# A change to a kernel

A Trainium2 kernel in raw Bass. Each change is traced through the code before it is run; then its result is given, and at the end why.

## The inputs

From the reference program:

~~~python
kernel_name = 'mk_adj_preln_d4_adj_r2_b0b21a'
~~~

The reference program's inputs, by name, type and shape:

~~~text
x: float32 [32, 256, 256]
adj: int32 [256, 256]
L0_gnn_W: float32 [256, 512]
L0_gnn_b: float32 [256]
L1_gnn_W: float32 [256, 256]
L1_gnn_a_src: float32 [256]
L1_gnn_a_dst: float32 [256]
L2_gnn_Wq: float32 [256, 256]
L2_gnn_bq: float32 [256]
L2_gnn_Wk: float32 [256, 256]
L2_gnn_bk: float32 [256]
L2_gnn_Wv: float32 [256, 256]
L2_gnn_bv: float32 [256]
L2_gnn_Wo: float32 [256, 256]
L2_gnn_bo: float32 [256]
L3_gnn_W_heads: float32 [4, 256, 256]
L3_gnn_a_heads: float32 [4, 512]
L3_gnn_W_out: float32 [1024, 256]
L3_gnn_a_out: float32 [512]
L3_gnn_w1: float32 [256, 256]
L3_gnn_b1: float32 [256]
L3_gnn_w2: float32 [256, 256]
L3_gnn_b2: float32 [256]
L3_gnn_ln_gamma: float32 [256]
L3_gnn_ln_beta: float32 [256]
~~~

## The kernel

This version passes the check below. Parts that the changes do not touch are left out, as marked.

~~~python
import concourse.bass as bass
from concourse import mybir
from contextlib import ExitStack
def adj_preln_kernel(nc, x, adj, adj_t, L0_W_t, L0_b, L1_W, L1_a_src, L1_a_dst,
                     Wq_t, bq, Wk_t, bk, Wv_t, bv, Wo_t, bo,
                     W_heads, a_heads, W_out, a_out, w1, b1, w2, b2, gamma, beta, out):
    F32, F32R = mybir.dt.float32, mybir.dt.float32r
    F16, BF16, I32 = mybir.dt.float16, mybir.dt.bfloat16, mybir.dt.int32
    ALU, ACT, AX = mybir.AluOpType, mybir.ActivationFunctionType, mybir.AxisListType
    B, N, D = x.shape
    P = 128
    C = N // P
    assert N == D == 2 * P
    HQ = 8
    DH = D // HQ
    HG = W_heads.shape[0]
    SCALE = float(DH) ** -0.5
    BIG = 1.0e30
    EPS = 1e-5
    SLOPE = [0.2] + [0.01] * (HG + 1)
    GOUT = HG + 1
    WC = D + 2
    VC = 3 * DH + 1
    BANK = 512
    PARTS = ((0, 0), (0, 1), (1, 0))
    XB, XI, PT = 4, 2, 2
    ctx = ExitStack()
    with ctx:
        def sb(name, shape, dt=F32):
            return ctx.enter_context(nc.sbuf_tensor(name, shape, dt))
        def sem(name):
            return ctx.enter_context(nc.semaphore(name))
# ... lines 33 to 55 left out
        b1_c = sb("b1_c", [P, C])
        aout_b = sb("aout_b", [P, 2, D])
        ident = sb("ident", [P, P])
        pow_half = sb("pow_half", [P, C])
# ... lines 60 to 76 left out
        whs = [sb(f"whs{k}", [P, 2, C, D], F32R) for k in range(HG)]
        tb3 = [sb(f"tb3{k}", [P, C, N]) for k in range(2)]
        ea3 = [sb(f"ea3{k}", [P, C, N]) for k in range(2)]
        eb3 = sb("eb3", [P, C, N])
        pT3 = [sb(f"pT3{k}", [P, 2, C, N], F32R) for k in range(PT)]
        rb = sb("rb", [P, C, N])
# ... lines 83 to 88 left out
        def by_layer(name, shape):
            return [sb(f"{name}{g}", shape) for g in range(HG + 2)]
# ... lines 91 to 98 left out
        NORMS = range(5)
# ... lines 100 to 103 left out
        ps = ctx.enter_context(nc.psum_tensor("ps", [P, 8 * BANK], F32))
        BX1, BY1, BA, BB, BV, BJ, BX, BY = range(8)
        def bank(k):
            return ps[:, k * BANK:(k + 1) * BANK].rearrange("p (c n) -> p c n", c=2)
        def wh1_banks():
            return ps[:, BX1 * BANK:(BX1 + 2) * BANK].rearrange("p (c n) -> p c n", c=2)
        def f(t):
            return t.bitcast(F32)
        def wh_parts(g):
            return wp1 if g == 0 else whs[(g - 1) % HG]
        def as_heads(t):
            return t[:].rearrange("p c (h d) -> p c h d", h=HQ)
        def v_part(k):
            return v3[:, :, :, k * DH:(k + 1) * DH]
        def tb(g):
            return tb1 if g == 0 else tb3[g % 2]
        def ea(g):
            return ea1 if g == 0 else ea3[g % 2]
        def eb(g):
            return eb1 if g == 0 else eb3
        def pT(g):
            return pT1 if g == 0 else pT3[g % PT]
        def probs_bank(g):
            return BX if g else BX1
        def source_cols(g):
            return cols0[:] if g == 0 else cols3[:, :, g - 1] if g < GOUT else colso[:, 0, :]
        stored = [sem(f"stored{k}") for k in range(XB)]
        loaded = [sem(f"loaded{k}") for k in range(XI)]
        lent = [t[:] for t in (lg[0], lg[1], pb[0], pb[1], cx, rb, fu, ea3[0], ea3[1], eb3, tb3[0], tb3[1], tb1, ea1, eb1)]
        adj_i, adjt_i, adj_f, adjt_f, linked = lent[-5:]
        NST = len(lent)
        products = rb5, fu5
        def halves(w, k):
            return w[k * D:(k + 1) * D, :].rearrange("(c p) n -> p c n", p=P)
# ... lines 138 to 145 left out
        NU = len(units)
        avecs = [(L1_a_src, L1_a_dst)] + [(a_heads[h, 0:D], a_heads[h, D:2 * D]) for h in range(HG)]
        avec = [t[:] for t in xs[1:]]
        avec += [t.bitcast(F32).rearrange("p t c n -> p (t c n)").rearrange("p (k n) -> p k n", k=2) for t in pT16]
        assert len(avec) >= len(avecs) and NU <= 2 * NST
        stage = [lent[n % NST] for n in range(NU)]
        def bcast(v):
            return v.rearrange("(o n) -> o n", o=1).broadcast_to([P, v.shape[0]])
        def column(v):
            return v.rearrange("(c p) -> p c", p=P)
# ... lines 156 to 166 left out
        def all_staged(n):
            return 32 if n | 1 < NU else 16
        with nc.Block() as block:
            @block.sync
            def _(sp):
                def load(n):
                    if NST - 5 <= n < NST:
                        sp.wait_ge(adjacency_made, 1)
                    if n >= NST:
                        is_plain = units[n - NST][2] is None
                        sp.wait_ge(split_lo[is_plain],
                                   sum((g is None) == is_plain for _, _, g in units[:n - NST + 1]))
                    sp.dma_start(stage[n], units[n][0]).then_inc(staged[n // 2], 16)
                sp.dma_start(adj_i.bitcast(I32), adj.rearrange("(c p) n -> p c n", p=P)).then_inc(adj_in, 16)
                sp.dma_start(adjt_i.bitcast(I32), adj_t.rearrange("(c p) n -> p c n", p=P)).then_inc(adj_in, 16)
                for n in range(4):
                    load(n)
                sp.dma_start(aout_b[:, 0, :], bcast(a_out[0:D])).then_inc(vectors_in, 16)
                sp.dma_start(aout_b[:, 1, :], bcast(a_out[D:2 * D])).then_inc(vectors_in, 16)
                for k, (a, b) in enumerate(avecs):
                    sp.dma_start(avec[k][:, 0, :], bcast(a)).then_inc(vectors_in, 16)
# ... lines 188 to 217 left out
            def _(act):
                for n, (_, dst, _) in enumerate(units):
                    act.wait_ge(staged[n // 2], all_staged(n))
                    act.activation(dst[:, 0, :, 0:D], stage[n], ACT.Copy).then_inc(split_hi, 1)
            @block.vector
            def _(dve):
                step = 0
                def chain(ins):
                    nonlocal step
                    step += 1
                    ins.then_inc(made, 1)
                    dve.wait_ge(made, step)
                dve.wait_ge(adj_in, 32)
                dve.tensor_copy(adjt_f, adjt_i.bitcast(I32))
# ... lines 232 to 263 left out
        TE, SC, VE, PO, SY = range(5)
        HOP = ((0.0, 0.2, 0.2, 0.2, 0.2), (0.22, 0.15, 0.15, 0.17, 0.2), (0.25, 0.13, 0.13, 0.16, 0.2),
               (0.16, 0.07, 0.06, 0.1, 0.2), (2.5, 2.5, 2.5, 2.5, 0.0))
        def ago(name, k=0, batches=1):
            return name, k, batches
        def norm_chain(a, n, *src):
            a("stats", n, VE, 0.68, ago("rows", n) if n < 4 else ago("final"), *src)
            a("aggr", n, VE, 0.19, ("stats", n))
            a("var", n, VE, 0.11, ("aggr", n))
            a("inv_std", n, PO, 0.78, ("var", n))
        def transposed(a, t, *src):
            a("rows_T", t, TE, 0.44, *src)
            a("rows_hi", t, SC, 0.5, ("rows_T", t))
            a("rows_lo", t, VE, 0.6, ("rows_hi", t))
        def product(a, name, k, early, late):
            a(name + "_hi_part", k, TE, 0.93, *early)
            a(name, k, TE, 0.47, (name + "_hi_part", k), *late)
        def weights(a, g, tmin_after):
            a("wh_hi", g, SC, 0.5, ("wh", g) if 1 <= g <= HG else ("cols", g), ago("attend", g),
              ago("attend", GOUT) if g == 1 else None, ("attend", 1) if g == GOUT else None)
            a("wh_lo", g, VE, 0.6, ("wh_hi", g))
            a("tmin", g, VE, 0.69, ("spread", g), *tmin_after)
        def softmax(a, g):
            a("top", g, VE, 0.14, ("tmin", g), ("cols", 1 if 1 <= g <= HG else g))
            a("leaky_top", g, VE, 0.14, ("top", g))
            a("biases", g, VE, 0.2, ("leaky_top", g))
            for c in range(C):
                a("exps", C * g + c, SC, 0.8, ("biases", g),
                  ("larger", C * (g - 1) + c) if g > 1 else ago("larger", C * (GOUT if g else 0) + c),
                  ("probs_T", g - 2) if g > 2 else ago("probs_T", (0, HG + 1, HG)[g]))
                a("larger", C * g + c, VE, 0.36, ("exps", C * g + c))
            a("inv_sum", g, VE, 0.1, *(("larger", C * g + c) for c in range(C)))
            if g:
                a("scale", g, *((PO, 0.95) if g < GOUT else (SC, 0.8)), ("inv_sum", g))
        def attended(a, g, bank_free, out_free):
            a("probs_T", g, TE, 0.44, ("scale", g) if g else ("larger", C - 1), *bank_free)
            a("probs_hi", g, SC, 0.5, ("probs_T", g), ("attend", g - PT) if g > PT else ago("ffn2") if g else None)
            a("probs_lo", g, VE, 0.6, ("probs_hi", g))
            if 1 <= g <= HG:
                a("attend", g, TE, 1.4, ("probs_lo", g), ("wh_lo", g), *out_free)
            else:
                product(a, "attend", g, (("probs_hi", g), ("wh_lo", g)) + out_free, (("probs_lo", g),))
        def elu_of(a, g):
            a("elu_relu", g, SC, 0.53, ("attend", g))
            a("elu_exp", g, SC, 0.54, ("elu_relu", g))
            a("elu", g, VE, 0.6, ("elu_exp", g), *((("hid_lo", g - 1),) if 1 < g < GOUT else ()),
              ago("final") if g == GOUT else None)
        def layers_0_1(a):
            a("load", 0, SY, 0.05, ago("rows", 0, XI), ago("x_deg", 0, XI))
# ... lines 313 to 360 left out
                a("values", h, TE, 0.37, ("pT16_lo", h), ("gather", h // 2 - 1) if h % 2 == 0 else ("values", h - 1))
                if h % 2:
                    a("gather", h // 2, VE, 0.6, ("values", h), ("normal", h // 2 - 1))
                    a("normal", h // 2, VE, 0.27, ("gather", h // 2))
            transposed(a, TR_CTX, ("normal", HQ // 2 - 1))
            product(a, "wo", 0, (("rows_hi", TR_CTX),), (("rows_lo", TR_CTX),))
            a("x3", 0, VE, 0.6, ("wo", 0), ("x_bo", 0))
        def layer_3(a):
            norm_chain(a, 3, ("x3", 0))
            a("rows", 3, VE, 0.65, ("inv_std", 3), *(ago("exps", C * HG + c) for c in range(C)))
            a("x_beta", 0, PO, 1.37, ("rows", 3))
            transposed(a, TR_HEADS, ("rows", 3), ago("rows_lo", TR_OUT))
            a("s_cols", 0, TE, 1.0, ("rows_lo", TR_HEADS))
            a("cols", 1, VE, 0.12, ("s_cols", 0))
            for g in range(1, HG + 1):
                a("spread", g, TE, 0.7, ("s_cols", 0), ("tmin", g - 1) if g > 1 else ago("elu", GOUT))
                a("wh", g, TE, 1.4, ("wh_lo", g - 1) if g > 1 else ("cols", 1))
                weights(a, g, tuple(("exps", C * (g - 2) + c) if g > 2 else ago("exps", C * (GOUT if g == 1 else HG) + c)
                                    for c in range(C)))
                softmax(a, g)
                attended(a, g, (("wh_lo", HG), ("probs_lo", g - 1)), (("elu", g - 1), ("tmin", HG)))
                elu_of(a, g)
                a("hid_hi", g, SC, 0.54, ("elu", g), ("join", g - 2) if g > 2 else ago("join", HG - 2 + g))
                a("hid_lo", g, *((VE, 0.7) if g == HG else (PO, 1.25)), ("hid_hi", g))
                product(a, "join", g, (("hid_hi", g), ago("y")), (("hid_lo", g),))
            g = GOUT
            a("cols", g, VE, 1.4, ("join", HG))
            a("spread", g, TE, 0.45, ("cols", g))
            weights(a, g, tuple(("exps", C * (g - 2) + c) for c in range(C)))
            softmax(a, g)
            attended(a, g, (("tmin", g),), (("elu", HG),))
            elu_of(a, g)
        def ffn(a):
            transposed(a, TR_OUT, ("elu", GOUT))
            a("out_b2", 0, PO, 1.37, ("rows_T", TR_OUT))
            product(a, "ffn1", 0, (("rows_hi", TR_OUT),), (("rows_lo", TR_OUT),))
            a("f1_full", 0, SC, 0.75, ("ffn1", 0))
            a("f1_hi", 0, SC, 0.54, ("f1_full", 0))
            a("f1_lo", 0, VE, 0.7, ("f1_hi", 0))
            product(a, "ffn2", 0, (("f1_hi", 0),), (("f1_lo", 0),))
            a("y", 0, VE, 0.6, ("ffn2", 0), ("out_b2", 0))
            norm_chain(a, 4, ("y", 0))
            a("y_gamma", 0, VE, 0.8, ("aggr", 4))
            a("final", 0, VE, 0.8, ("y_gamma", 0), ("inv_std", 4), ("x_beta", 0))
            a("store", 0, SY, 0.05, ("final", 0))
        def arrange():
            batches = []
            for u in range(B):
                names = {}
                def a(name, k, engine, cost, *after):
                    names[name, k] = dict(step=(name, k, u), engine=engine, cost=cost, rest=0.0, ready=0.0, then=[],
                                          after=[p for p in after if p] + [(name, k - 1), ago(name, k)])
                for layer in (layers_0_1, layer_2, layer_3, ffn):
                    layer(a)
                batches.append(names)
            todo = [st for names in batches for st in names.values()]
            for u, names in enumerate(batches):
                for st in names.values():
                    before = [names[p] for p in st["after"] if len(p) == 2 and p in names]
                    before += [batches[u - p[2]][p[:2]] for p in st["after"] if len(p) == 3 and u >= p[2]]
                    st["missing"] = len(before)
                    for p in before:
                        p["then"].append(st)
            def hop(p, st):
                return 0.0 if p["step"][0] == st["step"][0] else HOP[p["engine"]][st["engine"]]
            missing = {st["step"]: st["missing"] for st in todo}
            line = [st for st in todo if not st["missing"]]
            for st in line:
                for n in st["then"]:
                    missing[n["step"]] -= 1
                    if not missing[n["step"]]:
                        line.append(n)
            assert len(line) == len(todo)
            for st in reversed(line):
                st["rest"] = st["cost"] + max([n["rest"] + hop(st, n) for n in st["then"]], default=0.0)
            free, order = [0.0] * 5, []
            ready = [st for st in todo if not st["missing"]]
            while ready:
                start, st = min(((max(free[st["engine"]], st["ready"]), st) for st in ready),
                                key=lambda of: (round(of[0] / GRAIN), -of[1]["rest"]))
                free[st["engine"]] = start + st["cost"]
                order.append(st["step"])
                ready.remove(st)
                if st["step"][0]=="final" and st["step"][2]%6==1: print("FINAL",st["step"],start)
                for n in st["then"]:
                    n["ready"] = max(n["ready"], start + st["cost"] + hop(st, n))
                    n["missing"] -= 1
                    if not n["missing"]:
                        ready.append(n)
            assert len(order) == len(todo)
            return order
        GRAIN = 0.4
        def of(u, k, n):
            return u * n + k + 1
        TR_CTX, TR_HEADS, TR_OUT = 3, 4, 5
        def row_of(n):
            return TR_HEADS if n == 3 else n
        def rows_bank(t):
            return (BX1, BX1, BA, BB, BX, BX)[t]
        def rows_src(t):
            return (tb1, tb1, cx, cx, tb3[0], fu5)[t]
        def rows_parts(t):
            return (hT1, hT1, hT2, hT2, hT3, hT5)[t]
        LN_TR = (0, 1, 2, TR_HEADS)
        def head(g, u):
            return u + 1 if g == 0 else of(u, g - 1, GOUT)
        def head_chunk(g, c, u):
            return C * (head(g, u) - 1) + c + 1
        def each(name, n):
            return [sem(f"{name}{k}") for k in range(n)]
        def gat(name):
            pair = each(name, 2)
            return lambda g: pair[min(g, 1)]
        rows_ready, rows_T, rows_hi, rows_lo = (each(n, 6) for n in ("rows_ready", "rows_T", "rows_hi", "rows_lo"))
        var_ready, rstd_ready = each("var_ready", 5), each("rstd_ready", 5)
        deg_ready, bo_ready, beta_ready = sem("deg_ready"), sem("bo_ready"), sem("beta_ready")
        mj_done, mi_done, mj_hi, mj_lo, amj_done = (sem(n) for n in ("mj_done", "mi_done", "mj_hi", "mj_lo", "amj_done"))
        x_own, x2_done, x3_done, x_final = sem("x_own"), sem("x2_done"), sem("x3_done"), sem("x_final")
        wh_done, cols_ready, wh_hi, wh_lo = gat("wh_done"), gat("cols_ready"), gat("wh_hi"), gat("wh_lo")
        s_cols_done, s_cols_ready = sem("s_cols_done"), sem("s_cols_ready")
        dbc_done, tmin_done, bias_ready, exp_done = gat("dbc_done"), gat("tmin_done"), gat("bias_ready"), gat("exp_done")
        larger_done, sum_ready, prob_ready = gat("larger_done"), sem("sum_ready"), sem("prob_ready")
        pT_done, pT_hi, pT_lo, pv_done = gat("pT_done"), gat("pT_hi"), gat("pT_lo"), gat("pv_done")
        elu_relu, elu_exp, elu_done = sem("elu_relu"), sem("elu_exp"), sem("elu_done")
        hid_hi, hid_lo, joined = sem("hid_hi"), sem("hid_lo"), sem("joined")
        v_done, q_done, k_done = sem("v_done"), sem("q_done"), sem("k_done")
        q_full, q_hi, q_lo = sem("q_full"), sem("q_hi"), sem("q_lo")
        k_full, k_hi, k_lo = sem("k_full"), sem("k_hi"), sem("k_lo")
        v_full, v_a, v_r, v_b, v_c = (sem(n) for n in ("v_full", "v_a", "v_r", "v_b", "v_c"))
        s_done, min_ready, p_done, p_turned = (sem(n) for n in ("s_done", "min_ready", "p_done", "p_turned"))
        pT16_hi, pT16_lo, o_done, o_used = (sem(n) for n in ("pT16_hi", "pT16_lo", "o_done", "o_used"))
        wo_done = sem("wo_done")
        f1_done, f1_full, f1_hi, f1_lo, f2_done = (sem(n) for n in ("f1_done", "f1_full", "f1_hi", "f1_lo", "f2_done"))
        ob_ready, y_done = sem("ob_ready"), sem("y_done")
        vstep = sem("vstep")
        def batch(t, b):
            return t[b].rearrange("(c p) d -> p c d", p=P)
        def run_steps(block, order):
            @block.sync
            def _(sp):
                def load(_, u):
                    if u >= XI:
                        sp.wait_ge(rows_ready[0], u - XI + 1)
                        sp.wait_ge(deg_ready, u - XI + 1)
                        sp.dma_start(xin[u % XI][:], batch(x, u)).then_inc(loaded[u % XI], 16)
                def store(_, u):
                    sp.wait_ge(x_final, u + 1)
                    sp.dma_start(batch(out, u), xs[u % XB][:]).then_inc(stored[u % XB], 16)
                program = dict(load=load, store=store)
                for name, k, u in order:
                    if name in program:
                        program[name](k, u)
                for k in range(XB):
                    sp.wait_ge(stored[k], 16 * (B // XB))
            @block.gpsimd
            def _(pool):
                def inverse_std(n, u):
                    pool.wait_ge(var_ready[n], u + 1)
                    pool.tensor_tensor(rstd[n][:], ve[n][:], pow_half[:], ALU.pow).then_inc(rstd_ready[n], 1)
                def x_deg(_, u):
                    if u >= XI:
                        pool.wait_ge(loaded[u % XI], 16 * (u // XI))
                    if u >= XB:
                        pool.wait_ge(stored[u % XB], 16 * (u // XB))
                    pool.tensor_tensor(xs[u % XB][:], xin[u % XI][:], degb[:], ALU.add).then_inc(deg_ready, 1)
                def scale(g, u):
                    if g >= GOUT:
                        return
                    pool.wait_ge(sum_ready, head(g, u))
                    for c in range(C):
                        last = pool.tensor_scalar(ea(g)[:, c, :], ea(g)[:, c, :], rs[g][:, c:c + 1], 1.0,
                                                  ALU.mult, ALU.mult)
                    last.then_inc(prob_ready, 1)
                def low_of_q(_, u):
                    pool.wait_ge(q_hi, u + 1)
                    pool.tensor_tensor(qp[:, 1], lg[1][:], f(qp[:, 0]), ALU.subtract).then_inc(q_lo, 1)
                def value_rest(_, u):
                    pool.wait_ge(v_a, u + 1)
                    pool.tensor_tensor(pb[0][:], lg[0][:], v_part(0), ALU.subtract).then_inc(v_r, 1)
                def value_third(_, u):
                    pool.wait_ge(v_b, u + 1)
                    pool.tensor_tensor(v_part(2), as_heads(pb[0]), v_part(1), ALU.subtract).then_inc(v_c, 1)
                def x_bo(_, u):
                    pool.wait_ge(rows_ready[2], u + 1)
                    pool.tensor_tensor(xs[u % XB][:], xs[u % XB][:], bo_nan[:], ALU.add).then_inc(bo_ready, 1)
                def x_beta(_, u):
                    pool.wait_ge(rows_ready[TR_HEADS], u + 1)
                    for c in range(C):
                        last = pool.tensor_tensor(xs[u % XB][:, c, :], xs[u % XB][:, c, :], beta_b[:], ALU.add)
                    last.then_inc(beta_ready, 1)
                def low_of_hidden(g, u):
                    if g == HG:
                        return
                    pool.wait_ge(hid_hi, of(u, g - 1, HG))
                    pool.tensor_tensor(hid[g % 2][:, 1], fu[:], f(hid[g % 2][:, 0]), ALU.subtract).then_inc(hid_lo, 1)
                def out_b2(_, u):
                    pool.wait_ge(rows_T[TR_OUT], u + 1)
                    for c in range(C):
                        last = pool.tensor_tensor(fu5[:, c, :], fu5[:, c, :], b2_b[:], ALU.add)
                    last.then_inc(ob_ready, 1)
# ... lines 561 to 566 left out
            def _(act):
                def high_of_rows(t, u):
                    act.wait_ge(rows_T[t], u + 1)
                    if t == 0 and u:
                        act.wait_ge(wh_done(0), u)
                    act.activation(rows_parts(t)[:, 0], bank(rows_bank(t)),
                                   ACT.Relu if t in LN_TR else ACT.Copy).then_inc(rows_hi[t], 1)
                def high_of_mj(_, u):
                    act.wait_ge(mj_done, u + 1)
                    act.activation(wp1[:, 0], bank(BY1), ACT.Copy).then_inc(mj_hi, 1)
                def high_of_weights(g, u):
# ... lines 578 to 581 left out
                    else:
                        act.wait_ge(cols_ready(g), u + 1)
                    if 1 <= g <= HG and u:
                        act.wait_ge(pv_done(g), head(GOUT if g == 1 else g, u - 1))
                    if g == GOUT:
                        act.wait_ge(pv_done(1), head(1, u))
                    src = wh1_banks()[:, :, 0:D] if g == 0 else bank(BX if g < GOUT else BJ)
                    act.activation(wh_parts(g)[:, 0], src, ACT.Copy).then_inc(wh_hi(g), 1)
                def exps(k, u):
# ... lines 591 to 594 left out
                    elif u:
                        act.wait_ge(larger_done(g), head_chunk(g and GOUT, c, u - 1))
                    if g > 2:
                        act.wait_ge(pT_done(g), head(g - 2, u))
# ... lines 599 to 603 left out
                def scale_last(g, u):
                    if g < GOUT:
                        return
                    act.wait_ge(sum_ready, head(g, u))
                    for c in range(C):
                        last = act.activation(ea(g)[:, c, :], ea(g)[:, c, :], ACT.Copy, scale=rs[g][:, c:c + 1])
                    last.then_inc(prob_ready, 1)
                def high_of_attention(g, u):
                    act.wait_ge(pT_done(g), head(g, u))
                    if g > PT:
                        act.wait_ge(pv_done(g), head(g - PT, u))
                    elif g % PT == HG % PT and g and u:
                        act.wait_ge(f2_done, u)
                    act.activation(pT(g)[:, 0], bank(probs_bank(g)), ACT.Copy).then_inc(pT_hi(g), 1)
                def relu_of_negated(g, u):
                    act.wait_ge(pv_done(g), head(g, u))
                    act.activation(rb[:], bank(BY), ACT.Relu, scale=-1.0).then_inc(elu_relu, 1)
                def elu_exponential(g, u):
                    act.wait_ge(elu_relu, head(g, u))
                    act.activation(rb[:], rb[:], ACT.Exp, scale=-1.0).then_inc(elu_exp, 1)
                def high_of_q(_, u):
                    act.wait_ge(q_full, u + 1)
                    act.activation(qp[:, 0], lg[1][:], ACT.Copy).then_inc(q_hi, 1)
                def whole_k(_, u):
                    act.wait_ge(k_done, u + 1)
                    for c in range(C):
                        act.activation(pb[1][:, c, :], bank(BA)[:, c, :], ACT.Identity,
                                       bias=bk_c[:, c:c + 1]).then_inc(k_full, 1)
                def high_of_k(_, u):
                    act.wait_ge(k_full, C * (u + 1))
                    act.activation(kp[:, 0], pb[1][:], ACT.Copy).then_inc(k_hi, 1)
                def value_first(_, u):
                    act.wait_ge(v_full, u + 1)
                    act.activation(v_part(0), as_heads(lg[0]), ACT.Copy).then_inc(v_a, 1)
                def value_second(_, u):
                    act.wait_ge(v_r, u + 1)
                    act.activation(v_part(1), as_heads(pb[0]), ACT.Copy).then_inc(v_b, 1)
                def softmax_exp(h, u):
                    act.wait_ge(min_ready, of(u, h, HQ))
                    if h == 0:
                        act.wait_ge(v_c, u + 1)
                    if h >= 2:
                        act.wait_ge(p_turned, of(u, h - 2, HQ))
                    for c in range(C):
                        last = act.activation(pb[h % 2][:, c, :], lg[h % 2][:, c, :], ACT.Exp,
                                              bias=hmin[h % 2][:, c:c + 1], scale=-1.0)
                    last.then_inc(p_done, 1)
                def high_of_turned(h, u):
                    act.wait_ge(p_turned, of(u, h, HQ))
                    if h >= 2:
                        act.wait_ge(o_done, of(u, h - 2, HQ))
                    act.activation(pT16[h % 2][:, 0], bank(BB), ACT.Copy).then_inc(pT16_hi, 1)
                def high_of_hidden(g, u):
                    act.wait_ge(elu_done, of(u, g - 1, HG))
                    if g > 2:
                        act.wait_ge(joined, of(u, g - 3, HG))
                    act.activation(hid[g % 2][:, 0], fu[:], ACT.Copy).then_inc(hid_hi, 1)
                def whole_ffn(_, u):
                    act.wait_ge(f1_done, u + 1)
                    for c in range(C):
                        act.activation(rb5[:, c, :], bank(BJ)[:, c, :], ACT.Relu,
                                       bias=b1_c[:, c:c + 1]).then_inc(f1_full, 1)
                def high_of_ffn(_, u):
                    act.wait_ge(f1_full, C * (u + 1))
                    act.activation(f1p[:, 0], rb5[:], ACT.Copy).then_inc(f1_hi, 1)
# ... lines 669 to 677 left out
            def _(pe):
                LEFT_FRESH = {False: ((0, 0), (0, 1)), True: ((1, 0),), None: PARTS}
                RIGHT_FRESH = {False: ((0, 0), (1, 0)), True: ((0, 1),), None: PARTS}
                def product(dst, lhs, rhs, terms, passes, low, opens=True, closes=True):
                    n = 0
                    for t in range(terms):
                        for a, b in passes[low]:
                            n += 1
                            last = pe.matmul(dst, lhs(a, t), rhs(b, t), start=(not low and opens and n == 1),
                                             stop=(low is not False and closes
                                                   and n == terms * len(passes[low])))
                    return last
                def blk(k):
                    return slice(k * P, (k + 1) * P)
                def one_bank(c, low):
                    return (low is None or c == 0), (low is None or c == C - 1)
                def rows_from(k, src, w, low):
                    for c in range(C):
                        last = product(bank(k)[:, c, :], lambda a, t: src[:, a, t, blk(c)],
                                       lambda b, t: w[:, b, t, :], C, LEFT_FRESH, low, *one_bank(c, low))
                    return last
                def columns_from(k, src, w, low, passes=RIGHT_FRESH):
                    for c in range(C):
                        last = product(bank(k)[:, c, :], lambda a, t: w[:, a, t, blk(c)],
                                       lambda b, t: src[:, b, t, :], C, passes, low, *one_bank(c, low))
                    return last
                def transpose_to(k, src):
                    for kc in range(C):
                        for c in range(C):
                            last = pe.transpose(bank(k)[:, kc, blk(c)], src[:, c, blk(kc)], ident[:])
                    return last
# ... lines 709 to 724 left out
                def layer0_neighbours(_, u, low):
                    if not low:
                        pe.wait_ge(rows_hi[0], u + 1)
                        if u:
                            pe.wait_ge(x2_done, u)
                        rows_from(BY1, hT1, w0[:, :, C:2 * C, :], low)
                    else:
                        pe.wait_ge(rows_lo[0], u + 1)
                        rows_from(BY1, hT1, w0[:, :, C:2 * C, :], low).then_inc(mj_done, 1)
                def layer0_own(_, u):
                    pe.wait_ge(rows_lo[0], u + 1)
                    rows_from(BX1, hT1, w0[:, :, 0:C, :], None).then_inc(mi_done, 1)
                def layer0_sum(_, u):
                    pe.wait_ge(mj_lo, u + 1)
                    columns_from(BY1, wp1, at, None).then_inc(amj_done, 1)
                def spread_targets(g, u, low):
                    if low:
                        pe.wait_ge(rows_lo[1], u + 1)
                    else:
                        pe.wait_ge(rows_hi[1], u + 1)
                    last = product(bank(BY1)[:, 0, :], lambda a, t: w1g[:, a, t, D + 1:WC].broadcast_to([P, P]),
                                   lambda b, t: hT1[:, b, t, :], C, RIGHT_FRESH, low)
                    if low:
                        last.then_inc(dbc_done(0), 1)
                def spread_head_targets(g, u):
                    pe.wait_ge(rows_lo[TR_HEADS], u + 1)
                    if g > 1:
                        pe.wait_ge(tmin_done(g), head(g - 1, u))
                    elif u:
                        pe.wait_ge(rows_ready[TR_OUT], u)
                    product(bank(BY)[:, 0, :],
                            lambda a, t: wh[:, a, C * (g - 1) + t, D + 1:WC].broadcast_to([P, P]),
                            lambda b, t: hT3[:, b, t, :], C, RIGHT_FRESH, None).then_inc(dbc_done(g), 1)
                def spread_output_targets(g, u):
                    pe.wait_ge(cols_ready(g), u + 1)
                    pe.wait_ge(pT_lo(g), head(HG, u))
                    for c in range(C):
                        last = pe.matmul(bank(BX)[:, 0, blk(c)], colso[:, 1, c:c + 1].broadcast_to([P, P]),
                                         ident[:], start=True, stop=True)
                    last.then_inc(dbc_done(g), 1)
                def first_weights(_, u):
                    pe.wait_ge(rows_lo[1], u + 1)
                    product(wh1_banks()[:, 0, 0:WC], lambda a, t: hT1[:, a, t, blk(0)],
                            lambda b, t: w1g[:, b, t, :], C, LEFT_FRESH, None)
                def second_weights(_, u):
                    pe.wait_ge(tmin_done(0), u + 1)
                    product(wh1_banks()[:, 1, 0:WC], lambda a, t: hT1[:, a, t, blk(1)],
                            lambda b, t: w1g[:, b, t, :], C, LEFT_FRESH, None).then_inc(wh_done(0), 1)
                def source_columns(_, u):
                    pe.wait_ge(rows_lo[TR_HEADS], u + 1)
                    for c in range(C):
                        last = product(bank(BX)[:, 0, c * HG:(c + 1) * HG], lambda a, t: hT3[:, a, t, blk(c)],
                                       lambda b, t: wh[:, b, t::C, D], C, LEFT_FRESH, None)
                    last.then_inc(s_cols_done, 1)
                def head_weights(g, u):
                    if g == 1:
                        pe.wait_ge(s_cols_ready, u + 1)
                    else:
                        pe.wait_ge(wh_lo(g), head(g - 1, u))
                    rows_from(BX, hT3, wh[:, :, C * (g - 1):C * g, 0:D], None).then_inc(wh_done(g), 1)
# ... lines 785 to 798 left out
                def attend_in_head(g, u):
                    pe.wait_ge(pT_lo(g), head(g, u))
                    pe.wait_ge(wh_lo(g), head(g, u))
                    if g == 1:
                        pe.wait_ge(tmin_done(g), head(HG, u))
                    else:
                        pe.wait_ge(elu_done, of(u, g - 2, HG))
                    columns_from(BY, pT(g), wh_parts(g), None).then_inc(pv_done(g), 1)
                def attend_in_rows(g, u, low):
                    if not low:
                        pe.wait_ge(pT_hi(g), head(g, u))
                        pe.wait_ge(wh_lo(g), head(g, u))
                        if g:
                            pe.wait_ge(elu_done, of(u, HG - 1, HG))
                    else:
                        pe.wait_ge(pT_lo(g), head(g, u))
                    last = rows_from(BY if g else BY1, pT(g), wh_parts(g), low)
                    if low:
                        last.then_inc(pv_done(g), 1)
                def join_head(g, u, low):
                    if not low:
                        pe.wait_ge(hid_hi, of(u, g - 1, HG))
                        if g == 1 and u:
                            pe.wait_ge(y_done, u)
                    else:
                        pe.wait_ge(hid_lo, of(u, g - 1, HG))
                    for c in range(C):
                        opens, closes = one_bank(c, low)
                        last = product(bank(BJ)[:, c, :], lambda a, t: hid[g % 2][:, a, t, blk(c)],
                                       lambda b, t: wout[:, b, C * (g - 1) + t, :], C, LEFT_FRESH, low,
                                       opens and g == 1, closes and g == HG)
                    if low:
                        last.then_inc(joined, 1)
                def value(_, u, low):
                    if not low:
                        pe.wait_ge(rows_hi[2], u + 1)
                        if u:
                            pe.wait_ge(o_used, of(u - 1, HQ // 2 - 1, HQ // 2))
                        rows_from(BV, hT2, wv, low)
                    else:
                        pe.wait_ge(rows_lo[2], u + 1)
                        rows_from(BV, hT2, wv, low).then_inc(v_done, 1)
                def query(_, u, low):
                    if not low:
                        pe.wait_ge(rows_hi[2], u + 1)
                        if u:
                            pe.wait_ge(rows_lo[TR_CTX], u)
                        columns_from(BB, hT2, wq, low)
                    else:
                        pe.wait_ge(rows_lo[2], u + 1)
                        columns_from(BB, hT2, wq, low).then_inc(q_done, 1)
                def key(_, u):
                    pe.wait_ge(rows_lo[2], u + 1)
                    columns_from(BA, hT2, wk, None).then_inc(k_done, 1)
# ... lines 853 to 864 left out
                def transpose_probs(h, u):
                    pe.wait_ge(p_done, of(u, h, HQ))
                    if h:
                        pe.wait_ge(pT16_lo, of(u, h - 1, HQ))
                    transpose_to(BB, pb[h % 2]).then_inc(p_turned, 1)
# ... lines 870 to 881 left out
                def context_out(_, u, low):
                    if not low:
                        pe.wait_ge(rows_hi[TR_CTX], u + 1)
                        rows_from(BA, hT2, wo, low)
                    else:
                        pe.wait_ge(rows_lo[TR_CTX], u + 1)
                        rows_from(BA, hT2, wo, low).then_inc(wo_done, 1)
                def ffn_in(_, u, low):
                    if not low:
                        pe.wait_ge(rows_hi[TR_OUT], u + 1)
                        columns_from(BJ, hT5, wf1, low)
                    else:
                        pe.wait_ge(rows_lo[TR_OUT], u + 1)
                        columns_from(BJ, hT5, wf1, low).then_inc(f1_done, 1)
                def ffn_out(_, u, low):
                    if not low:
                        pe.wait_ge(f1_hi, u + 1)
                        rows_from(BJ, f1p, wf2, low)
                    else:
                        pe.wait_ge(f1_lo, u + 1)
                        rows_from(BJ, f1p, wf2, low).then_inc(f2_done, 1)
                program = dict(rows_T=transpose_rows, mi=layer0_own, amj=layer0_sum, wh_first=first_weights,
                               s_cols=source_columns, probs_T=transpose_attention, k=key, scores=scores,
# ... lines 905 to 921 left out
            def _(dve):
                marks = {}
                count = [0]
                def mark(ins, key):
                    count[0] += 1
                    ins.then_inc(vstep, 1)
                    marks[key] = count[0]
                def after(key):
                    if key in marks:
                        dve.wait_ge(vstep, marks[key])
                def norm_src(n, u):
                    return xin[u % XI] if n == 0 else fu5 if n == 4 else xs[u % XB]
                def stats_of(n, u):
                    if n == 0 and u >= XI:
                        dve.wait_ge(loaded[u % XI], 16 * (u // XI))
                    if n == 1:
                        after(("x", u % XB))
                    elif n:
                        dve.wait_ge((x2_done, x3_done, y_done)[n - 2], u + 1)
                    if u:
                        dve.wait_ge(rows_ready[row_of(n)] if n < 4 else x_final, u)
                    for c in range(C):
                        last = dve.bn_stats(stats[n][:, c, :], norm_src(n, u)[:, c, :])
                    mark(last, ("stats", n))
                def aggregate(n, u):
                    after(("stats", n))
                    for c in range(C):
                        last = dve.bn_aggr(mv[n][:, c, :], stats[n][:, c, :])
                    mark(last, ("aggr", n))
                def variance(n, u):
                    after(("aggr", n))
                    dve.tensor_scalar(ve[n][:], mv[n][:, :, 1], EPS, None, ALU.add).then_inc(var_ready[n], 1)
                def norm_rows(n, u):
                    t = row_of(n)
                    dve.wait_ge(rstd_ready[n], u + 1)
                    if u:
                        if n == 0:
                            dve.wait_ge(exp_done(0), C * u)
                        elif n == 2:
                            dve.wait_ge(rows_T[TR_CTX], u)
                        elif n == 3:
                            dve.wait_ge(exp_done(1), head_chunk(HG, C - 1, u - 1))
                    for c in range(C):
                        last = dve.tensor_scalar(rows_src(t)[:, c, :], norm_src(n, u)[:, c, :], mv[n][:, c, 0:1],
                                                 rstd[n][:, c:c + 1], ALU.subtract, ALU.mult)
                    last.then_inc(rows_ready[t], 1)
                def low_of_rows(t, u):
                    dve.wait_ge(rows_hi[t], u + 1)
                    src = bank(rows_bank(t))
                    dst, hi = rows_parts(t)[:, 1], f(rows_parts(t)[:, 0])
                    if t in LN_TR:
                        ins = dve.scalar_tensor_tensor(out=dst, in0=src, scalar=0.0, in1=hi,
                                                       op0=ALU.max, op1=ALU.subtract)
                    else:
                        ins = dve.tensor_tensor(dst, src, hi, ALU.subtract)
                    ins.then_inc(rows_lo[t], 1)
                def low_of_mj(_, u):
                    dve.wait_ge(mj_hi, u + 1)
                    dve.tensor_tensor(wp1[:, 1], bank(BY1), f(wp1[:, 0]), ALU.subtract).then_inc(mj_lo, 1)
                def x_plus_own(_, u):
                    dve.wait_ge(mi_done, u + 1)
                    dve.wait_ge(deg_ready, u + 1)
                    xu = xs[u % XB]
                    for c in range(C):
                        last = dve.scalar_tensor_tensor(out=xu[:, c, :], in0=bank(BX1)[:, c, :], scalar=deg[:, c:c + 1],
                                                        in1=xu[:, c, :], op0=ALU.mult, op1=ALU.add)
                    last.then_inc(x_own, 1)
                def x_plus_neighbours(_, u):
                    dve.wait_ge(amj_done, u + 1)
                    dve.wait_ge(x_own, u + 1)
                    xu = xs[u % XB]
                    mark(dve.tensor_tensor(xu[:], xu[:], bank(BY1), ALU.add), ("x", u % XB))
                def x_plus_attention(_, u):
                    dve.wait_ge(pv_done(0), u + 1)
                    after(("x", u % XB))
                    after(("rs", 0))
                    xu = xs[u % XB]
                    for c in range(C):
                        last = dve.scalar_tensor_tensor(out=xu[:, c, :], in0=bank(BY1)[:, c, :], scalar=rs[0][:, c:c + 1],
                                                        in1=xu[:, c, :], op0=ALU.mult, op1=ALU.add)
                    last.then_inc(x2_done, 1)
                def x_plus_context(_, u):
                    dve.wait_ge(wo_done, u + 1)
                    dve.wait_ge(bo_ready, u + 1)
                    xu = xs[u % XB]
                    dve.tensor_tensor(xu[:], xu[:], bank(BA), ALU.add).then_inc(x3_done, 1)
                def source_and_target_columns(g, u):
                    if g == 0:
                        dve.wait_ge(wh_done(0), u + 1)
                        dve.tensor_copy(cols0[:], wh1_banks()[:, :, D]).then_inc(cols_ready(0), 1)
                    elif g == 1:
                        dve.wait_ge(s_cols_done, u + 1)
                        dve.tensor_copy(cols3[:], bank(BX)[:, 0, 0:C * HG].rearrange("p (c g) -> p c g", c=C))\
                            .then_inc(s_cols_ready, 1)
                    else:
                        dve.wait_ge(joined, of(u, HG - 1, HG))
                        for k in (1, 0):
                            for c in range(C):
                                last = dve.tensor_tensor_reduce(
                                    out=(tb3[0], eb3)[k][:, c, :], in0=bank(BJ)[:, c, :], in1=aout_b[:, k, :],
                                    scale=1.0 - 2.0 * k, scalar=0.0, op0=ALU.mult, op1=ALU.add,
                                    accum_out=colso[:, k, c:c + 1])
                        last.then_inc(cols_ready(g), 1)
                def low_of_weights(g, u):
                    dve.wait_ge(wh_hi(g), head(g, u))
                    src = wh1_banks()[:, :, 0:D] if g == 0 else bank(BX if g < GOUT else BJ)
                    dve.tensor_tensor(wh_parts(g)[:, 1], src, f(wh_parts(g)[:, 0]), ALU.subtract).then_inc(wh_lo(g), 1)
                def masked_minimum(g, u):
                    m = maskp if g == 0 else mask3p
                    dve.wait_ge(dbc_done(g), head(g, u))
                    if g > 2:
                        dve.wait_ge(exp_done(g), head_chunk(g - 2, C - 1, u))
                    elif g and u:
                        dve.wait_ge(exp_done(g), head_chunk(GOUT if g == 1 else HG, C - 1, u - 1))
                    src = bank(BY1)[:, 0, :] if g == 0 else bank(BY)[:, 0, :] if g < GOUT else bank(BX)[:, 0, :]
                    for c in range(C):
                        last = dve.tensor_tensor_reduce(
                            out=tb(g)[:, c, :], in0=src, in1=m[:, c, :], scale=1.0,
                            scalar=3.0e38, op0=ALU.add, op1=ALU.min, accum_out=dmin[g][:, c:c + 1])
                    last.then_inc(tmin_done(g), 1)
                def top_logit(g, u):
                    dve.wait_ge(tmin_done(g), head(g, u))
                    if 1 <= g <= HG:
                        dve.wait_ge(s_cols_ready, u + 1)
                    else:
                        dve.wait_ge(cols_ready(g), u + 1)
                    mark(dve.tensor_tensor(zz[g][:], source_cols(g), dmin[g][:], ALU.subtract), ("zz", g))
                def leaky_top(g, u):
                    after(("zz", g))
                    mark(dve.scalar_tensor_tensor(out=mm[g][:], in0=zz[g][:], scalar=SLOPE[g], in1=zz[g][:],
                                                  op0=ALU.mult, op1=ALU.max), ("mm", g))
                def exp_biases(g, u):
                    after(("mm", g))
                    dve.tensor_tensor(bias1[g][:], source_cols(g), mm[g][:], ALU.subtract)
                    dve.scalar_tensor_tensor(out=bias2[g][:], in0=source_cols(g), scalar=SLOPE[g], in1=mm[g][:],
                                             op0=ALU.mult, op1=ALU.subtract).then_inc(bias_ready(g), 1)
                def larger_branch(k, u):
                    g, c = k // C, k % C
                    dve.wait_ge(exp_done(g), head_chunk(g, c, u))
                    dve.scalar_tensor_tensor(out=ea(g)[:, c, :], in0=ea(g)[:, c, :], scalar=1.0,
                                             in1=eb(g)[:, c, :], op0=ALU.mult, op1=ALU.max,
                                             accum_out=psums[g][:, c:c + 1]).then_inc(larger_done(g), 1)
                def inverse_sums(g, u):
                    dve.wait_ge(larger_done(g), head_chunk(g, C - 1, u))
                    if g:
                        dve.reciprocal(rs[g][:], psums[g][:]).then_inc(sum_ready, 1)
                    else:
                        mark(dve.reciprocal(rs[0][:], psums[0][:]), ("rs", 0))
                        after(("rs", 0))
                        mark(dve.tensor_tensor(rs[0][:], rs[0][:], has[:], ALU.mult), ("rs", 0))
                def low_of_attention(g, u):
                    dve.wait_ge(pT_hi(g), head(g, u))
                    dve.tensor_tensor(pT(g)[:, 1], bank(probs_bank(g)), f(pT(g)[:, 0]), ALU.subtract)\
                        .then_inc(pT_lo(g), 1)
                def elu(g, u):
                    dve.wait_ge(elu_exp, head(g, u))
                    if 1 < g < GOUT:
                        dve.wait_ge(hid_lo, of(u, g - 2, HG))
                    dve.scalar_tensor_tensor(out=fu[:] if g < GOUT else fu5[:], in0=rb[:], scalar=-1.0,
                                             in1=bank(BY), op0=ALU.add, op1=ALU.max)\
                        .then_inc(elu_done if g < GOUT else rows_ready[TR_OUT], 1)
                def low_of_last_head(g, u):
                    if g < HG:
                        return
                    dve.wait_ge(hid_hi, of(u, g - 1, HG))
                    dve.tensor_tensor(hid[g % 2][:, 1], fu[:], f(hid[g % 2][:, 0]), ALU.subtract).then_inc(hid_lo, 1)
                def low_of_k(_, u):
                    dve.wait_ge(k_hi, u + 1)
                    dve.tensor_tensor(kp[:, 1], pb[1][:], f(kp[:, 0]), ALU.subtract).then_inc(k_lo, 1)
                def whole_q(_, u):
                    dve.wait_ge(q_done, u + 1)
                    for c in range(C):
                        last = dve.tensor_scalar(lg[1][:, c, :], bank(BB)[:, c, :], bq_c[:, c:c + 1], -SCALE,
                                                 ALU.add, ALU.mult)
                    last.then_inc(q_full, 1)
                def whole_v(_, u):
                    dve.wait_ge(v_done, u + 1)
                    for c in range(C):
                        last = dve.tensor_tensor(lg[0][:, c, :], bank(BV)[:, c, :], bv_b[:], ALU.add)
                    last.then_inc(v_full, 1)
# ... lines 1102 to 1113 left out
                def low_of_turned(h, u):
                    dve.wait_ge(pT16_hi, of(u, h, HQ))
                    dve.tensor_tensor(pT16[h % 2][:, 1], bank(BB), pT16[h % 2][:, 0], ALU.subtract)\
                        .then_inc(pT16_lo, 1)
                def two_heads(p):
                    return cx[:, :, 2 * p * DH:(2 * p + 2) * DH].rearrange("p c (h d) -> p h c d", h=2)
                def gather_values(p, u):
                    dve.wait_ge(o_done, of(u, 2 * p + 1, HQ))
                    after(("ctx",))
                    o = ps[:, BV * BANK:BV * BANK + 2 * C * VC].rearrange("p (g v) -> p g v", v=VC)
                    dve.reciprocal(rden[:], o[:, :, 3 * DH])
                    for hh in range(2):
                        last = dve.tensor_reduce(
                            out=two_heads(p)[:, hh], axis=AX.X, op=ALU.add,
                            in_=o[:, hh * C:hh * C + C, 0:3 * DH].rearrange("p c (t d) -> p c d t", t=3))
                    last.then_inc(o_used, 1)
                def normalise(p, u):
                    dve.wait_ge(o_used, of(u, p, HQ // 2))
                    for hh in range(2):
                        r = rden[:, hh * C:hh * C + C].rearrange("p (c o) -> p c o", o=1)
                        last = dve.tensor_tensor(two_heads(p)[:, hh], two_heads(p)[:, hh],
                                                 r.broadcast_to([P, C, DH]), ALU.mult)
                    if p == HQ // 2 - 1:
                        last.then_inc(rows_ready[TR_CTX], 1)
                    else:
                        mark(last, ("ctx",))
                def low_of_ffn(_, u):
                    dve.wait_ge(f1_hi, u + 1)
                    dve.tensor_tensor(f1p[:, 1], rb5[:], f(f1p[:, 0]), ALU.subtract).then_inc(f1_lo, 1)
                def ffn_sum(_, u):
                    dve.wait_ge(f2_done, u + 1)
                    dve.wait_ge(ob_ready, u + 1)
                    dve.tensor_tensor(fu5[:], fu5[:], bank(BJ), ALU.add).then_inc(y_done, 1)
                def times_gamma(_, u):
                    after(("aggr", 4))
                    for c in range(C):
                        last = dve.scalar_tensor_tensor(out=fu5[:, c, :], in0=fu5[:, c, :], scalar=mv[4][:, c, 0:1],
                                                        in1=gamma_b[:], op0=ALU.subtract, op1=ALU.mult)
                    mark(last, ("yg",))
                def result(_, u):
                    dve.wait_ge(rstd_ready[4], u + 1)
                    after(("yg",))
                    dve.wait_ge(beta_ready, u + 1)
                    xu = xs[u % XB]
                    for c in range(C):
                        last = dve.scalar_tensor_tensor(out=xu[:, c, :], in0=fu5[:, c, :], scalar=rstd[4][:, c:c + 1],
                                                        in1=xu[:, c, :], op0=ALU.mult, op1=ALU.add)
                    last.then_inc(x_final, 1)
                program = dict(stats=stats_of, aggr=aggregate, var=variance, rows=norm_rows, rows_lo=low_of_rows,
# ... lines 1163 to 1167 left out
                               pT16_lo=low_of_turned, gather=gather_values, normal=normalise, x3=x_plus_context,
                               f1_lo=low_of_ffn, y=ffn_sum, y_gamma=times_gamma, final=result)
                for name, k, u in order:
                    if name in program:
# ... lines 1172 to 1174 left out
def kernel(**inputs):
# ... lines 1176 to 1179 left out
    def t(a):
        return np.ascontiguousarray(np.asarray(a).T)
# ... lines 1182 to 1193 left out
    args = [nc.dram_tensor(k, a.shape, _mybir.dt.from_np(a.dtype), kind="ExternalInput").ap()
            for k, a in arrays.items()]
    out = nc.dram_tensor("out", g["x"].shape, _mybir.dt.float32, kind="ExternalOutput").ap()
# ... lines 1197 to 1200 left out
~~~

## The check

Each version is built for the chip and then run in the instruction-level simulator with its race detector on. The run must end, and the outputs must be finite and agree with the reference within bounds. A version can fail by a data race, a semaphore race, a deadlock, NaN or inf, wrong values, a read of memory that it has not written, or a refusal by the build. The simulator fills memory that was never written with NaN and refuses most reads of bytes that still belong to an earlier tile. The race detector takes semaphore waits and drains, with what follows from them, as order. Queue order serves between TensorE's matmuls and transposes, except in the row-tile case below; on another engine it does not order a compute instruction's write after an earlier compute instruction's read, whatever the distance. It also counts as data races, when nothing orders them, two engines on one PSUM bank and 32-partition quadrant, reads included; two matmuls from different row tiles of one tiling mode into one bank and quadrant; and two Pool instructions in which different Q7 cores both read or both write the same 16 partitions, the cores being counted from each operand's start partition. A wait on an engine's compute instruction covers its earlier compute instructions. Most reads of SBUF or PSUM bytes last written under another tensor's name are refused, padding included.

## Change 1, to the kernel above

~~~diff
--- before.py
+++ after.py
@@ -433,6 +433,8 @@
             assert len(line) == len(todo)
             for st in reversed(line):
                 st["rest"] = st["cost"] + max([n["rest"] + hop(st, n) for n in st["then"]], default=0.0)
+            for st in todo:
+                st["rest"] += LEAN * st["step"][2]
             free, order = [0.0] * 5, []
             ready = [st for st in todo if not st["missing"]]
             while ready:
@@ -441,7 +443,6 @@
                 free[st["engine"]] = start + st["cost"]
                 order.append(st["step"])
                 ready.remove(st)
-                if st["step"][0]=="final" and st["step"][2]%6==1: print("FINAL",st["step"],start)
                 for n in st["then"]:
                     n["ready"] = max(n["ready"], start + st["cost"] + hop(st, n))
                     n["missing"] -= 1
@@ -449,7 +450,7 @@
                         ready.append(n)
             assert len(order) == len(todo)
             return order
-        GRAIN = 0.4
+        GRAIN, LEAN = 0.1, 15.0
         def of(u, k, n):
             return u * n + k + 1
         TR_CTX, TR_HEADS, TR_OUT = 3, 4, 5
~~~

### Trace

1. The diff by hunk.
- Hunk 1: after the `rest` pass, `st["rest"] += LEAN * st["step"][2]` adds 15.0 × batch number to every step's priority.
- Hunk 2: the `print("FINAL",...)` line goes.
- Hunk 3: `GRAIN = 0.4` becomes `GRAIN, LEAN = 0.1, 15.0`.
- No buffer, bank, wait or increment is edited. The emission order of all five engines changes.

2. Names. `arrange` reads `GRAIN` and `LEAN` as closure variables, assigned where `GRAIN` was before. `st["step"]` is `(name, k, u)`, so index 2 is u: batch 0 gains 0, batch 1 gains 15, batch 2 gains 30. `min` uses only the key tuple, so dicts are never compared. The removed print carries no wait. This closes.

3. Is the order still topological? A step enters `ready` only when `missing` reaches 0; `rest` only ranks. Each step also follows `(name, k - 1)` and `ago(name, k)`. Marks such as `("zz", g)` therefore stay in batch order. A deadlock would need a wait without an edge. Checked: `store` on `x_final` has ("final", 0), `x_bo` waits `rows_ready[2]`, and `join` g=1 on `y_done` has `ago("y")`. None found in the printed lines.

4. Can `hid_lo`, raised by Pool for g<HG and DVE for HG, mix across batches? Head 1 of u+1 needs `act.wait_ge(pv_done(g), head(GOUT ...))` in `high_of_weights`. That attend follows `joined` HG of u, hence `hid_lo` HG of u. Closed by that wait.

5. `fu5`: `elu` at GOUT of u+1 has the edge `ago("final")` but no matching wait. It waits `elu_exp`, which follows `probs_lo` GOUT of u+1 on DVE; that covers `final` of u if it was emitted earlier on DVE. A whole layer 3 lies between, so a shift of 15 is unlikely to reverse it.

6. `tb3[0]` has several writers. `rows_src(4)` is `tb3[0]`, written by `norm_rows(3, u)`, whose buffer wait is `dve.wait_ge(exp_done(1), head_chunk(HG, C - 1, u - 1))`. The GOUT branch of `source_and_target_columns` writes `out=(tb3[0], eb3)[k]`, so k=0 puts scratch products in `tb3[0]`. Which comes first: rows(3,u+1) or cols(GOUT,u)?

7. Edges. `a("rows", 3, ...)` follows inv_std 3 and `ago("exps", C * HG + c)`, nothing about cols GOUT. `a("cols", g, VE, 1.4, ("join", HG))` names nothing of the next batch. The reader, `transposed(a, TR_HEADS, ("rows", 3), ago("rows_lo", TR_OUT))`, comes after cols GOUT of u. With order exps(HG,u), rows(3,u+1), cols(GOUT,u), rows_T(TR_HEADS,u+1), the normalized rows are overwritten by attention products before the transpose. Neither a wait nor an edge forbids it.

8. Does the new order reach it? From exps(HG,u) to cols(GOUT,u) lie larger, scale, probs_T, attend 1.4, elu, hid and join: about 10 µs. Layers 0 to 2 of u+1 use other banks and another `xs` slot, so they run beside layer 3 of u.

9. Both paths meet at rows_T(TR_HEADS,u+1). rows(3,u+1) has about 1.5 µs left to that point; cols(GOUT,u) has roughly 14 to 16 (cols, spread, tmin, exps, scale, attend, elu, transpose, hops). Before the change cols ranks higher, and batch u+1 tends to finish later. Now u+1 gains 15, so rows(3,u+1) scores about 16.5. It and its predecessors rank level with or above cols, inside the window of step 8. Left-out lines keep the exact schedule open.

10. Symptom. If rows(3,u+1) precedes `elu` or `hid_lo` of HG on DVE, the wait on `joined` covers it, and the two writes are ordered. Nothing is then a race, and the data is finite but wrong. If it falls just before cols, the two DVE writes have no such wait, and a race report is conceivable.

11. Other reuses close: `rows(2)` waits `rows_T[TR_CTX]` for `cx`, `query` waits `rows_lo[TR_CTX]` for BB, `value` waits `o_used` for BV, and `rows(0)` waits `exp_done(0)` for `tb1`.

12. Forecast: the only serious place found is `tb3[0]`, where safety rests on schedule timing that LEAN moves by about the margin. Overwritten rows, giving wrong finite values, are the likeliest failure; a pass remains possible if cols stays ahead in every batch.

Verdict before the run: it gives wrong values (chance of passing: 45 in 100).

### Result

The version failed with a data race.

~~~text
RaceCondition: Single-core race (core 0)
WRITE(tb30) without proper synchronization with prior op WRITE(tb30) which is DVE instruction #423, but this WRITE is only synchronized with DVE instructions through #420.
Prior Instruction I-29945 : DVE TensorScalarPtr wait:S[exp_done1]>=8 out=[dt.float32@tb30_set:[[512, 128], [1, 256]]] in=[dt.float32@xs1_set:[[512, 128], [1, 256]], dt.float32@mv3_set:[[4, 128], [1, 1]], dt.float32@rstd3_set:[[2, 128], [1, 1]]] op0=AluOpType.subtract reverse0=False op1=AluOpType.mult reverse1=False apply_transpose=False is_tensor_scalar_addr=False is_scalar_tensor_tensor=False is_tensor_tensor_scan=False negate_second_output=False 
Current Instruction I-29950 : DVE TENSOR_TENSOR_REDUCE out=[dt.float32@tb30_set:[[512, 128], [1, 256]], dt.float32@colso_set:[[4, 128], [1, 1]]] in=[dt.float32@ps_set+2560:[[4096, 128], [1, 256]], dt.float32@aout_b_set:[[512, 128], [1, 256]], 0, 1] isa_opcode=174 verify=True op_name=TENSOR_TENSOR_REDUCE rd1_en=True subdim=0 shape=CustomDveShape.TTSS imm2=0.0 row=1 perf_max=0 stateful=False 
~~~

## Trying a fix

Steps 6, 7 and 10 found this: #423 is rows(3,1), whose `exp_done1>=8` gives HG=4; cols(GOUT,0) then rewrites tb30, covered only through #420. A repair needs both edge and `cols_ready` wait. Step 5's `fu5` reuse lacks the same wait; `x_final` supplies it.

~~~diff
--- before.py
+++ after.py
@@ -368,5 +368,5 @@
         def layer_3(a):
             norm_chain(a, 3, ("x3", 0))
-            a("rows", 3, VE, 0.65, ("inv_std", 3), *(ago("exps", C * HG + c) for c in range(C)))
+            a("rows", 3, VE, 0.65, ("inv_std", 3), ago("cols", GOUT), *(ago("exps", C * HG + c) for c in range(C)))
             a("x_beta", 0, PO, 1.37, ("rows", 3))
             transposed(a, TR_HEADS, ("rows", 3), ago("rows_lo", TR_OUT))
@@ -963,4 +963,5 @@
                         elif n == 3:
                             dve.wait_ge(exp_done(1), head_chunk(HG, C - 1, u - 1))
+                            dve.wait_ge(cols_ready(GOUT), u)
                     for c in range(C):
                         last = dve.tensor_scalar(rows_src(t)[:, c, :], norm_src(n, u)[:, c, :], mv[n][:, c, 0:1],
@@ -1077,4 +1078,6 @@
                 def elu(g, u):
                     dve.wait_ge(elu_exp, head(g, u))
+                    if g == GOUT and u:
+                        dve.wait_ge(x_final, u)
                     if 1 < g < GOUT:
                         dve.wait_ge(hid_lo, of(u, g - 2, HG))
~~~

The edge puts cols(GOUT,u-1) before rows(3,u) in the order, and `cols_ready(GOUT)` at u makes the two writes of `tb3[0]` ordered, so the normalized rows survive. The `x_final` wait rests on the existing `ago("final")` edge. Each count rises once per batch, and both edges point to an earlier batch, so no deadlock follows. The remaining risk is another reuse in left-out lines that the leaning order exposes; a pass is more likely than not. Chance of passing: 80 in 100.

The patched version passed the check.

The run confirms that the patch ends the race; the patched version was not run on a chip. The patch cures the fault and gives up the overlap of rows(3,u+1) with the time before cols(GOUT,u). "A repair needs both" is too strong: moving the scratch product out of `tb3[0]` is another place to mend. The edge, the `cols_ready` wait and the `x_final` wait were not run apart, so the need of each wait is unproven.

## Why change 1 failed

The deciding rule stands in the check and the message: waits and drains count as order, and the Vector engine's queue does not order these two writes. In the passing kernel only the emitted order, with the waits inside it, kept them apart (likely). The new priorities (`LEAN`, perhaps with the finer `GRAIN`; the runs do not separate them) changed that order.

A chip is harmed even if both writes land in order. `rows_T` of batch 1 has the edge `ago("rows_lo", TR_OUT)`, so it comes after batch 0's columns and would transpose scratch products.

The trace in hindsight. Steps 6 to 9 found the buffer, the missing edge and the reordering. Step 9 miscounted what `rows` has left: its cost of 0.65 and the hop of 0.25 give 0.9 µs, not about 1.5, so it scores about 15.9; the comparison with `cols` stands. Step 12 went wrong by forecasting "wrong finite values" although step 10 had already written "the two DVE writes have no such wait".

Step 10 treated coverage by `joined` and its absence as two cases without asking which is likely. After `hid_lo` of head 4, DVE must await the late half of `join`: 0.25 hop, 0.47, 0.2 hop, at least 0.92 µs in the schedule's costs. A ready `rows` step costs 0.65 and fits that gap, beyond what `joined` covers. The exact slot rests on left-out lines, so the printed costs show only that the race was possible, not that it was the likelier slot. But a race detected during the run precedes any comparison of outputs, so one batch with its `rows` in that gap is enough for a race report.

The chance of 45 was too generous once step 9 had placed the rows level with or above the columns.

To carry over. When a change alters a scheduler's priorities, check every buffer with several users, across batches too, for an edge that keeps each use ahead of the next write and for a wait, direct or through a chain, that orders the two. Where two writes on the Vector engine are ordered only by the queue, forecast the race report, since it comes before any comparison of values.
